# A change to a kernel

A Trainium2 kernel in raw Bass. Each change is traced through the code before it is run; then its result is given, and at the end why.

## The inputs

From the reference program:

~~~python
kernel_name = 'mk_cond_seq_d4_seqx_r2_5f41d9'
~~~

The reference program's inputs, by name, type and shape:

~~~text
x: float32 [2, 2048, 512]
cond_2048: float32 [2, 1024]
mask_BxS_ff1: float32 [2, 2048]
mask_BxS_ik0: int32 [2, 2048]
mask_BxSx1_fk1: float32 [2, 2048, 1]
L0_cond_ln_g: float32 [512]
L0_cond_ln_b: float32 [512]
L0_cond_ada_w: float32 [1536, 1024]
L0_cond_ada_b: float32 [1536]
L0_cond_in_proj_w: float32 [2048, 512]
L0_cond_conv_w: float32 [1024, 4]
L0_cond_conv_b: float32 [1024]
L0_cond_x_proj_w: float32 [96, 1024]
L0_cond_dt_proj_w: float32 [1024, 64]
L0_cond_dt_proj_b: float32 [1024]
L0_cond_A_log: float32 [1024, 16]
L0_cond_D_param: float32 [1024]
L0_cond_out_proj_w: float32 [512, 1024]
L1_cond_norm_w: float32 [512]
L1_cond_norm_b: float32 [512]
L1_cond_q_w: float32 [512, 512]
L1_cond_q_b: float32 [512]
L1_cond_k_w: float32 [512, 512]
L1_cond_k_b: float32 [512]
L1_cond_v_w: float32 [512, 512]
L1_cond_v_b: float32 [512]
L1_cond_emb_w: float32 [1024, 1024]
L1_cond_emb_b: float32 [1024]
L1_cond_sb_norm_w: float32 [512]
L1_cond_sb_norm_b: float32 [512]
L1_cond_out_w: float32 [512, 512]
L1_cond_out_b: float32 [512]
L2_cond_norm_scale: float32 [512]
L2_cond_norm_bias: float32 [512]
L2_cond_Wq: float32 [512, 512]
L2_cond_bq: float32 [512]
L2_cond_Wk: float32 [512, 512]
L2_cond_bk: float32 [512]
L2_cond_Wv: float32 [512, 512]
L2_cond_bv: float32 [512]
L2_cond_film_emb_W: float32 [1024, 1024]
L2_cond_film_emb_b: float32 [1024]
L2_cond_film_norm_scale: float32 [512]
L2_cond_film_norm_bias: float32 [512]
L2_cond_film_out_W: float32 [512, 512]
L2_cond_film_out_b: float32 [512]
L3_cond_ln_w: float32 [512]
L3_cond_ln_b: float32 [512]
L3_cond_Wq: float32 [512, 512]
L3_cond_bq: float32 [512]
L3_cond_Wk: float32 [512, 512]
L3_cond_bk: float32 [512]
L3_cond_Wv: float32 [512, 512]
L3_cond_bv: float32 [512]
L3_cond_W_emb: float32 [1024, 1024]
L3_cond_b_emb: float32 [1024]
L3_cond_ln2_w: float32 [512]
L3_cond_ln2_b: float32 [512]
L3_cond_W_out: float32 [512, 512]
L3_cond_b_out: float32 [512]
~~~

## The kernel

This version passes the check below. Parts that the changes do not touch are left out, as marked.

~~~python
from contextlib import ExitStack
import concourse.bass as bass
from concourse import mybir
F32 = mybir.dt.float32
F32R = mybir.dt.float32r
I32 = mybir.dt.int32
ACT = mybir.ActivationFunctionType
ALU = mybir.AluOpType
AX = mybir.AxisListType
P = 128
NB = 2
S = 2048
D = 512
KD = D // P
CH = 512
# ... lines 16 to 28 left out
        self.engine, self.sem, self.base, self.per, self.n = engine, sem, base, per, 0
# ... lines 30 to 38 left out
class Room:
# ... lines 40 to 42 left out
    def sb(self, name, shape, dt=F32):
        return self.ctx.enter_context(self.nc.sbuf_tensor(f"{self.stage}_{name}", shape, dt))
    def ps(self, name, shape, dt=F32):
        return self.ctx.enter_context(self.nc.psum_tensor(f"{self.stage}_{name}", shape, dt))
# ... lines 47 to 61 left out
def column(cols, name, first=0, count=None):
    at = 0
# ... lines 64 to 69 left out
    return bass.AP(tensor=vec.tensor, offset=vec.offset, ap=[[0, parts], [1, vec.shape[0]]])
# ... lines 71 to 81 left out
        self.keep, self.layer, self.w = keep, layer, w
        self.ps_row = banks[0:2]
        self.ps = banks[2][:, 0:2 * KD * NB].rearrange("p (t b) -> p t b", b=NB)
        self.row = r.sb(f"film{layer}_row", [NB, 2 * D])
# ... lines 86 to 93 left out
    for half in range(2):
# ... lines 95 to 101 left out
        mm = nc.tensor.transpose(f.ps[:, t, :], f.row[:, t * P:(t + 1) * P], f.keep["ident"][0:NB, 0:NB])
    mm.then_inc(f.made, 1)
def film_dve(nc, dve, f):
    _, bias, norm_w, norm_b = FILMS[f.layer]
    cols, col = f.keep["cols"], f.keep["film"][:, f.layer]
    on_batches = lambda v: v.unsqueeze(2).to_broadcast([P, KD, NB])
    for half in range(2):
# ... lines 109 to 111 left out
    for part in range(2):
        slot = part if f.layer else 1 - part
# ... lines 114 to 166 left out
def stage_mamba(nc, a, keep, out):
    with ExitStack() as ctx:
# ... lines 169 to 173 left out
        SLOTS = 3
        OUT_STEPS = [1, 4, 8, 11, 15, 18, 22, 25]
# ... lines 176 to 187 left out
        cols = keep["cols"]
# ... lines 189 to 218 left out
        bank = [r.ps(f"bank{i}", [P, CH]) for i in range(8)]
        ident, gate, neg_half = keep["ident"], keep["gate"], keep["neg_half"]
# ... lines 221 to 270 left out
        def _(pool):
# ... lines 272 to 278 left out
            def chunk(b, c, first, more):
                it = b * NC_B + c
                for i in range(CG):
# ... lines 282 to 284 left out
                    nc.gpsimd.tensor_tensor(hc[:, i % SLOTS, :, :], h[:, i % SLOTS, :, :],
                                            bc[:, N + g * G:N + (g + 1) * G, :], ALU.mult).then_inc(s["hc_done"], 1)
# ... lines 287 to 294 left out
        def _(act):
# ... lines 296 to 298 left out
            nc.scalar.activation(a_neg[:, :, :], a_log, ACT.Exp).then_inc(s["setup_done"], 1)
            act.wait_ge(s["setup_done"], 1)
            nc.scalar.activation(a_neg[:, :, :], a_neg[:, :, :], ACT.Copy, scale=-1.0).then_inc(s["setup_done"], 1)
            for half in range(2):
                nc.scalar.activation(pick[half * BC_ROWS:(half + 1) * BC_ROWS, :], ident[0:BC_ROWS, 0:BC_ROWS],
                                     ACT.Copy).then_inc(s["setup_done"], 1)
# ... lines 305 to 309 left out
            def start(b):
                act.wait_ge(s["turned"], b * NC_B * KD)
                for i, v in enumerate((fa, fb)):
                    nc.scalar.activation(film[:, i, :].unsqueeze(2), v[:, :, bass.ds(b, 1)], ACT.Copy).then_inc(s["film_set"], 1)
# ... lines 314 to 316 left out
            def chunk(b, c, first, more):
                it = b * NC_B + c
                own = Chain(act, s["own_act"], it, 2 * CT)
                for e in range(CT + 1):
                    if e < CT:
# ... lines 322 to 324 left out
                        nc.scalar.activation(x_ext[:, e % 2, CONV - 1:], bank[e % 4][:, :], ACT.Copy).then_inc(s["ext_copied"], 1)
# ... lines 326 to 331 left out
                nc.scalar.activation(dt_r[:, :], bank[6][0:RANK, :], ACT.Copy).then_inc(s["part_a_done"], 1)
                nc.scalar.activation(bc_parts[0:BC_ROWS, :], bank[6][RANK:RANK + BC_ROWS, :], ACT.Copy).then_inc(s["part_a_done"], 1)
# ... lines 334 to 348 left out
                for n in range(0, BC_ROWS, 2):
                    act.wait_ge(s["bc_mm"], it * BC_ROWS + n + 1)
                    nc.scalar.activation(bc[:, n, :], bank[n % 4][:, :], ACT.Copy).then_inc(s["bc_act_done"], 1)
                for i in range(CG):
# ... lines 353 to 355 left out
                    act.wait_ge(s["h_done"], it * CG + max(i - SLOTS + 1, 0))
                    for j in range(G):
                        n = g * G + j
                        last = nc.scalar.activation(da[i % SLOTS][:, j, :], dt[:, ct % 2, :], ACT.Exp, scale=a_neg[:, ct, n:n + 1])
                    last.then_inc(s["da_done"], 1)
# ... lines 361 to 373 left out
        def _(dve):
# ... lines 375 to 388 left out
            def add_residual(b, it, t):
                dve.wait_ge(s["out_mm"], it * TT + t + 1)
                nc.vector.tensor_tensor(bank[t][:, :], bank[t][:, :], gate[:, bass.ds(b, 1), :].rearrange("p a d -> p (a d)"),
                                        ALU.mult).then_inc(s["out_gated"], 1)
# ... lines 393 to 395 left out
            def normalise(it):
                dve.wait_ge(s["rstd_done"], it + 1)
                for t in range(TT):
                    last = nc.vector.tensor_scalar(x_in[:, t, :], x_in[:, t, :], mv[:, t, 0:1], rstd[:, t:t + 1],
                                                   ALU.subtract, ALU.mult)
                last.then_inc(s["x_normed"], 1)
# ... lines 402 to 406 left out
            def chunk(b, c, first, more):
# ... lines 408 to 410 left out
                for e in range(CT):
# ... lines 412 to 421 left out
                    for j in range(1, CONV):
                        own.wait()
                        last = nc.vector.scalar_tensor_tensor(out=conv[:, w, :], in0=x_ext[:, w, j:j + CH],
# ... lines 425 to 428 left out
                    last.then_inc(s["conv_done"], 1)
                dve.wait_ge(s["part_a_done"], it * 2 + 2)
                nc.vector.tensor_tensor(bc_parts[BC_ROWS:2 * BC_ROWS, :], bank[6][RANK:RANK + BC_ROWS, :],
                                        bc_parts[0:BC_ROWS, :].bitcast(F32), ALU.subtract).then_inc(s["part_b_done"], 1)
# ... lines 433 to 445 left out
                def drive(i):
# ... lines 447 to 453 left out
                    dve.wait_ge(s["hc_done"], it * CG + max(i - SLOTS + 1, 0))
                    if i >= SLOTS:
                        dve.wait_ge(own.sem, saved[i - SLOTS])
# ... lines 457 to 469 left out
                for i in range(CG):
# ... lines 471 to 478 left out
                    for j in range(G):
                        last = nc.vector.tensor_tensor_scan(h[:, i % SLOTS, j, :], da[i % SLOTS][:, j, :], h[:, i % SLOTS, j, :],
                                                            state[:, ct, g * G + j:g * G + j + 1], ALU.mult, ALU.add)
                    last.then_inc(s["h_done"], 1)
# ... lines 483 to 500 left out
        def _(pe):
# ... lines 502 to 521 left out
            def chunk(b, c, first, more):
# ... lines 523 to 545 left out
                for n in range(BC_ROWS):
                    if n >= 4:
                        done = s["bc_dve_done"] if n % 2 else s["bc_act_done"]
                        pe.wait_ge(done, it * N + n // 2 - 1)
                    nc.tensor.matmul(bank[n % 4][:, :], pick[:, n:n + 1].to_broadcast([2 * BC_ROWS, P]), bc_parts[:, :],
                                     start=True, stop=True).then_inc(s["bc_mm"], 1)
                for i in range(CG):
# ... lines 553 to 563 left out
                    if i in OUT_STEPS and not first:
                        t, half = divmod(OUT_STEPS.index(i), 2)
                        if t == 0 and half == 0:
                            pe.wait_ge(s["bc_act_done"], (it + 1) * N)
                            pe.wait_ge(s["bc_dve_done"], (it + 1) * N)
                        project_back(it - 1, t, half)
                    if i in Z_STEPS:
                        e = Z_STEPS.index(i)
                        if e == 0:
                            pe.wait_ge(s["wz_in"], (it + 1) * 16)
                            if first:
                                pe.wait_ge(s["bc_act_done"], (it + 1) * N)
                                pe.wait_ge(s["bc_dve_done"], (it + 1) * N)
                        if e < 2 and not first:
                            pe.wait_ge(s["out_done"], it * TT - TT + e + 1)
                        elif e >= 2:
# ... lines 580 to 596 left out
class Norm:
    def __init__(self, r, keep, banks=None):
# ... lines 599 to 604 left out
        self.bank = banks or [r.ps(f"norm_bank{i}", [P, CH]) for i in range(4)]
        self.ident, self.neg_half = keep["ident"], keep["neg_half"]
# ... lines 607 to 609 left out
def norm_load(sp, m, rows, it):
    sp.wait_ge(m.transposed, it * KD)
    sp.dma_start(m.x[:, :, :], rows[bass.ds(it * CH, CH), :].rearrange("(t p) d -> p t d", p=P)).then_inc(m.x_loaded, 16)
def norm_dve(nc, dve, m, own, it, src):
    for t in range(TT):
        last = nc.vector.bn_stats(m.stats[:, t, :], src(t))
    own.inc(last)
    own.wait()
    nc.vector.memset(m.var_eps[:, :], 0.0)
    for t in range(TT):
        last = nc.vector.bn_aggr(m.mv[:, t, :], m.stats[:, t, :])
    own.inc(last)
# ... lines 622 to 625 left out
    for t in range(TT):
        last = nc.vector.tensor_scalar(m.x[:, t, :], src(t), m.mv[:, t, 0:1], m.rstd[:, t:t + 1],
                                       ALU.subtract, ALU.mult)
    last.then_inc(m.x_normed, 1)
# ... lines 630 to 632 left out
def norm_pe(nc, pe, m, it, bank=None, read=None):
    pe.wait_ge(m.x_normed, it + 1)
    pe.wait_ge(m.turned, it * KD)
    for k in range(KD):
        if read:
            pe.wait_ge(*read(k))
        for t in range(TT):
            mm = nc.tensor.transpose((bank or m.bank)[k][:, t * P:(t + 1) * P], m.x[:, t, k * P:(k + 1) * P], m.ident[:, :])
        mm.then_inc(m.transposed, 1)
def norm_act(nc, act, m, it, func, scale, bias, bank=None):
# ... lines 643 to 645 left out
def take_film(nc, act, m, batch_film, film, b, film_set):
    act.wait_ge(m.turned, b * NC_B * KD)
    for i, v in enumerate(film):
        nc.scalar.activation(batch_film[:, i, :].unsqueeze(2), v[:, :, bass.ds(b, 1)], ACT.Copy).then_inc(film_set, 1)
# ... lines 650 to 656 left out
DH1 = D // H1
QT = S // P
NT = NB * QT
def stage_qkv(nc, a, keep, src, parts, mask_parts, v, spare):
    with ExitStack() as ctx:
# ... lines 662 to 671 left out
        bank = [r.ps(f"bank{i}", [P, CH]) for i in range(4)]
        w_in = [r.sem(f"w_in_{n}") for n in "qkv"]
        names = "small_in mask_done mask_stored v_mm v_biased v_done qk_mm full_done first_done second_done own_dve"
        s = {n: r.sem(n) for n in names.split()}
        stored = [r.sem(f"stored{i}") for i in range(2)]
        cols = keep["cols"]
        g, bvec = column(cols, "L1_cond_norm_w"), column(cols, "L1_cond_norm_b")
        qk_bias = [column(cols, "L1_cond_q_b"), column(cols, "L1_cond_k_b")]
# ... lines 680 to 682 left out
        films = [Film(r, keep, i + 1, spare[:, i * (QT // 2):(i + 1) * (QT // 2), :],
# ... lines 684 to 697 left out
        def _(pool):
            def chunk(it, c, more):
                for i in range(NQ):
                    which, mt = divmod(i, KD)
                    pool.wait_ge(s["second_done"], it * NQ + i + 1)
                    pool.dma_start(parts[which, :, mt * P:(mt + 1) * P, bass.ds(it * CH, CH)].rearrange("a p s -> p a s"),
# ... lines 704 to 709 left out
        def _(pe):
            def chunk(it, c, more):
# ... lines 712 to 719 left out
                for i in range(NQ):
                    which, mt = divmod(i, KD)
# ... lines 722 to 737 left out
        def _(act):
# ... lines 739 to 747 left out
            nc.scalar.activation(mrow_parts[:, 0, :], mrow[:, :], ACT.Copy).then_inc(s["mask_done"], 1)
# ... lines 749 to 751 left out
            with act.Fori(0, NB) as b:
                def chunk(it, c, more):
                    for t in range(TT):
                        act.wait_ge(s["v_biased"], it * TT + t + 1)
                        nc.scalar.activation(v[:, bass.ds(c * TT + t, 1), bass.ds(b * D, D)].rearrange("p a d -> p (a d)"),
                                             vb[:, t % 2, :], ACT.Copy,
                                             scale=mask[:, bass.ds(it * TT + t, 1)]).then_inc(s["v_done"], 1)
                    for i in range(NQ):
                        which, mt = divmod(i, KD)
# ... lines 761 to 766 left out
                        nc.scalar.activation(pair[:, i % 2, 0, :], full[:, i % 2, :], ACT.Copy).then_inc(s["first_done"], 1)
                    if more:
                        norm(it + 1)
                each_chunk(act, b, norm, chunk)
        @block.vector
        def _(dve):
            dve.wait_ge(s["small_in"], 48)
            nc.vector.tensor_scalar(mrow[:, :], mrow[:, :], 1e6, -1e6, ALU.mult, ALU.add).then_inc(s["mask_done"], 1)
            dve.wait_ge(s["mask_done"], 2)
            nc.vector.tensor_tensor(mrow_parts[:, 1, :], mrow[:, :], mrow_parts[:, 0, :].bitcast(F32), ALU.subtract).then_inc(s["mask_done"], 1)
            def norm(it):
                own = Chain(dve, s["own_dve"], it, DVE_NORM)
                dve.wait_ge(m.x_loaded, (it + 1) * 16)
                norm_dve(nc, dve, m, own, it, lambda t: m.x[:, t, :])
                own.end()
            def chunk(it, c, more):
                for t in range(TT):
                    dve.wait_ge(s["v_mm"], it * TT + t + 1)
                    dve.wait_ge(s["v_done"], it * TT + max(t - 1, 0))
                    nc.vector.tensor_tensor(vb[:, t % 2, :], bank[t % 2][:, :], v_b[:, :], ALU.add).then_inc(s["v_biased"], 1)
                for i in range(NQ):
                    dve.wait_ge(s["first_done"], it * NQ + i + 1)
                    nc.vector.tensor_tensor(pair[:, i % 2, 1, :], full[:, i % 2, :], pair[:, i % 2, 0, :].bitcast(F32),
                                            ALU.subtract).then_inc(s["second_done"], 1)
                    if i == NORM_AT and more:
                        norm(it + 1)
            with dve.Fori(0, NB) as b:
                each_chunk(dve, b, norm, chunk)
            for film in films:
                film_dve(nc, dve, film)
def stage_attention(nc, a, keep, parts, mask_parts, max_rows, v, y):
# ... lines 798 to 832 stand in the diff
            f = h * DH1
            at = bass.ds(b * S, S)
            part = lambda which, p: parts[which, p, bass.ds(f, DH1), at]
            sp.dma_start(k_st[slot][0:DH1, :].bitcast(F32), part(1, 0)).then_inc(s["stack_in"], 16)
            sp.dma_start(k_st[slot][DH1:2 * DH1, :].bitcast(F32), part(1, 1)).then_inc(s["stack_in"], 16)
            sp.dma_start(k_st[slot][2 * DH1:3 * DH1, :].bitcast(F32), part(1, 0)).then_inc(s["stack_in"], 16)
            sp.dma_start(k_st[slot][3 * DH1:3 * DH1 + 2, :].bitcast(F32), mask_parts[:, at]).then_inc(s["stack_in"], 16)
            sp.dma_start(q_st[slot][0:DH1, :].bitcast(F32), part(0, 0)).then_inc(s["stack_in"], 16)
            sp.dma_start(q_st[slot][DH1:2 * DH1, :].bitcast(F32), part(0, 0)).then_inc(s["stack_in"], 16)
            sp.dma_start(q_st[slot][2 * DH1:3 * DH1, :].bitcast(F32), part(0, 1)).then_inc(s["stack_in"], 16)
        NSTACK = 7
        def each_head(engine, head):
            head(0, 0, True, False)
            with engine.Fori(0, HEADS // 2 - 1) as i:
                head(2 * i + 1, 1, False, False)
                head(2 * i + 2, 0, False, False)
# ... lines 849 to 856 stand in the diff
                for slot in range(2):
                    hd = b * H1 + 2 * hp + slot
                    sp.wait_ge(s["stack_free"], hd + 2)
                    load_stacks(sp, b, 2 * hp + slot, slot)
                    sp.wait_ge(s["m_second"], hd + 1)
                    sp.dma_start(max_rows[slot].rearrange("a (q j) -> q a j", j=P), m_parts[:, :, :].bitcast(F32)).then_inc(s["m_stored"], 16)
                    sp.wait_ge(s["m_stored"], (hd + 1) * 16)
# ... lines 864 to 903 stand in the diff
                                 k_st[slot][0:ROWS_MAX, kc * CH:(kc + 1) * CH], start=True, stop=True).then_inc(s["max_mm"], 1)
            def turn_max(hd):
                pe.wait_ge(s["m_done"], hd + 1)
                nc.tensor.transpose(ps_max[0][0:QT, 0:P], m_all[:, :], keep["ident"][:, :]).then_inc(s["m_turned"], 1)
            def score_mm(hd, slot, st):
# ... lines 909 to 915 stand in the diff
                                          q_st[slot][0:ROWS, q0:q0 + CH], start=True, stop=True)
# ... lines 917 to 945 stand in the diff
                    if st + 1 < STEPS:
                        score_mm(hd, slot, st + 1)
# ... lines 948 to 979 stand in the diff
        def _(act):
            def first_part(hd):
                act.wait_ge(s["m_turned"], hd + 1)
                act.wait_ge(s["m_stored"], hd * 16)
                nc.scalar.activation(m_parts[:, 0, :], ps_max[0][0:QT, 0:P], ACT.Copy, scale=-1.0).then_inc(s["m_first"], 1)
# ... lines 985 to 1004 stand in the diff
        def _(dve):
            def reduce(hd, i):
                qt, kc = divmod(i, S // CH)
                dve.wait_ge(s["max_mm"], hd * NMAX + i + 1)
                nc.vector.tensor_reduce(mx[:, qt, kc:kc + 1], ps_max[i % 2][:, :], AX.X, ALU.max).then_inc(s["max_red"], 1)
            def all_max(hd):
                dve.wait_ge(s["max_red"], (hd + 1) * NMAX)
                dve.wait_ge(s["m_turned"], hd)
                nc.vector.tensor_reduce(m_all[:, :], mx[:, :, :], AX.X, ALU.max).then_inc(s["m_done"], 1)
            def second_part(hd):
                dve.wait_ge(s["m_first"], hd + 1)
# ... lines 1016 to 1052 stand in the diff
                    if NMAX - 1 in tiles:
# ... lines 1054 to 1066 stand in the diff
                reduce(0, i)
            all_max(0)
            second_part(0)
            each_head(dve, head)
def stage_out(nc, a, keep, film, w_name, b_name, y, src, out):
    with ExitStack() as ctx:
        r = Room(nc, ctx, f"out{film}")
        m = Norm(r, keep)
        w = r.sb("w", [P, KD, D])
        bias = r.sb("bias", [P, D])
        x_res = r.sb("x_res", [P, 4, D])
        bank = [r.ps(f"bank{i}", [P, CH]) for i in range(4)]
        batch_film = r.sb("batch_film", [P, 2, KD])
        names = "weights_in residual_in film_set o_mm biased out_done stored own_dve"
        s = {n: r.sem(n) for n in names.split()}
        fa, fb = keep["film"][:, film, 0], keep["film"][:, film, 1]
        film_3 = Film(r, keep, 3, r.sb("film3_w", [P, KC, 2 * D])[:, :, :], bank)
        block = ctx.enter_context(nc.Block())
        @block.sync
        def _(sp):
            sp.dma_start(w[:, :, :], a[w_name].rearrange("(k p) n -> p k n", p=P)).then_inc(s["weights_in"], 16)
            sp.dma_start(bias[:, :], row_on_all(a[b_name])).then_inc(s["weights_in"], 16)
            film_load(sp, film_3, a)
            with sp.Fori(0, NCH) as it:
                sp.wait_ge(s["stored"], it * 16 * TT)
                sp.dma_start(x_res[:, :, :], src[bass.ds(it * CH, CH), :].rearrange("(t p) d -> p t d", p=P)).then_inc(s["residual_in"], 16)
                for t in range(TT):
                    sp.wait_ge(s["out_done"], it * TT + t + 1)
                    sp.dma_start(out[bass.ds(it * CH + t * P, P), :], x_res[:, t, :]).then_inc(s["stored"], 16)
            sp.wait_ge(s["stored"], NCH * TT * 16)
# ... lines 1097 to 1101 left out
        def _(pe):
            pe.wait_ge(s["weights_in"], 32)
            def chunk(it, c, more):
                pe.wait_ge(m.turned, (it + 1) * KD)
                for t in range(TT):
# ... lines 1107 to 1110 left out
                    mm.then_inc(s["o_mm"], 1)
# ... lines 1112 to 1118 left out
        def _(act):
            with act.Fori(0, NB) as b:
                take_film(nc, act, m, batch_film, (fa, fb), b, s["film_set"])
                def norm(it):
                    act.wait_ge(s["o_mm"], it * TT)
# ... lines 1124 to 1126 left out
        def _(dve):
            dve.wait_ge(s["weights_in"], 32)
            with dve.Fori(0, NB) as b:
                def norm(it, c):
                    own = Chain(dve, s["own_dve"], it, DVE_NORM)
                    norm_dve(nc, dve, m, own, it, lambda t: y[:, bass.ds(c * TT + t, 1), bass.ds(b * D, D)].rearrange("p a d -> p (a d)"))
                    own.end()
                def chunk(it, c, more):
                    for t in range(TT):
                        dve.wait_ge(s["o_mm"], it * TT + t + 1)
# ... lines 1137 to 1144 left out
def stage_linear(nc, a, keep, layer, heads, names_of, int_mask, over_v, src, out):
    with ExitStack() as ctx:
        r = Room(nc, ctx, f"lin{layer}")
        dh = D // heads
        ident = keep["ident"]
        tb = [r.ps(f"turn_bank{i}", [P, CH]) for i in range(4)]
        mb = [r.ps(f"mm_bank{i}", [P, CH]) for i in range(4)]
# ... lines 1152 to 1157 left out
        v_all = r.sb("v_all", [P, QT, D])
# ... lines 1159 to 1176 left out
        names = ("small_in blocks_set mask_set q_mm q_biased q_max q_exp q_done q_turned qt_done k_mm k_done k_reduced v_mm "
                 "v_biased v_done mask_loaded mask_made kmax_done kexp_done k_scaled k_turned kn_act kn_dve kv_mm kv_done y_mm "
                 "o_mm biased out_done residual_in stored film_set own_dve own_norm own2_dve")
        s = {n: r.sem(n) for n in names.split()}
        cols = keep["cols"]
        g, bvec, k_bias = (column(cols, names_of[n]) for n in ("norm_w", "norm_b", "bk"))
# ... lines 1183 to 1189 left out
        def _(sp):
            with sp.Fori(0, NB) as b:
                def start(it):
# ... lines 1193 to 1195 left out
                    sp.dma_start(mask_row[:, :], row_on_all(mask_flat[bass.ds(it * CH, CH)])).then_inc(s["mask_loaded"], 16)
                each_chunk(sp, b, start, lambda it, c, more: start(it + 1) if more else None)
                for c in range(NC_B):
                    it = b * NC_B + c
                    sp.wait_ge(s["stored"], it * 16)
                    sp.dma_start(x_res[:, :, :], src[bass.ds(it * CH, CH), :].rearrange("(t p) d -> p t d", p=P)).then_inc(s["residual_in"], 16)
                    sp.wait_ge(s["out_done"], (it + 1) * TT)
                    sp.dma_start(out[bass.ds(it * CH, CH), :].rearrange("(t p) d -> p t d", p=P), x_res[:, :, :]).then_inc(s["stored"], 16)
# ... lines 1204 to 1216 left out
        def _(pe):
            with pe.Fori(0, NB) as b:
# ... lines 1219 to 1221 left out
                def chunk(it, c, more):
# ... lines 1223 to 1246 left out
                    for k in range(KD):
                        pe.wait_ge(m1.turned, (it + 1) * KD + (k + 1 if more else 0))
                        for t in range(TT):
                            mm = nc.tensor.transpose(tb[k][:, t * P:(t + 1) * P], q[:, t, k * P:(k + 1) * P], ident[:, :])
# ... lines 1251 to 1254 left out
                pe.wait_ge(s["v_done"], (b + 1) * QT)
# ... lines 1256 to 1258 left out
                def turn_k(tt):
                    if tt >= 4:
                        pe.wait_ge(s["kn_dve" if tt % 2 else "kn_act"], b * (QT // 2) + tt // 2 - 1)
                    for mt in range(KD):
                        mm = nc.tensor.transpose(tb[tt % 4][:, mt * P:(mt + 1) * P], k_t[:, mt, tt * P:(tt + 1) * P], ident[:, :])
# ... lines 1264 to 1266 left out
                for tt in range(QT):
                    if tt + 2 < QT:
                        turn_k(tt + 2)
                    pe.wait_ge(s["kn_dve" if tt % 2 else "kn_act"], b * (QT // 2) + tt // 2 + 1)
                    for mt in range(KD):
                        k_part = kn[:, tt % 4, mt * P:(mt + 1) * P]
                        v_part = v_all[:, tt, mt * P:(mt + 1) * P]
                        mm = nc.tensor.matmul(mb[0][:, mt * P:(mt + 1) * P], v_part if over_v else k_part,
                                              k_part if over_v else v_part, start=(tt == 0 and mt == 0),
                                              stop=(tt == QT - 1), skip_group_check=True)
# ... lines 1277 to 1287 left out
                for c in range(NC_B):
# ... lines 1289 to 1293 left out
                    for t in range(TT):
# ... lines 1295 to 1297 left out
                        mm.then_inc(s["o_mm"], 1)
        @block.scalar
        def _(act):
# ... lines 1301 to 1306 left out
            with act.Fori(0, NB) as b:
# ... lines 1308 to 1310 left out
                def chunk(it, c, more):
                    act.wait_ge(s["q_max"], it + 1)
                    nc.scalar.activation(q[:, :, :], q[:, :, :], ACT.Exp).then_inc(s["q_exp"], 1)
                    act.wait_ge(s["kv_mm"], b * QT)
                    for t in range(TT):
                        act.wait_ge(s["v_biased"], it * TT + t + 1)
                        nc.scalar.activation(v_all[:, bass.ds(c * TT + t, 1), :].rearrange("p a d -> p (a d)"), vb[:, t % 2, :], ACT.Copy,
                                             scale=mask_col[:, bass.ds(it * TT + t, 1)]).then_inc(s["v_done"], 1)
                    if more:
                        norm(it + 1)
                    for k in range(KD):
                        act.wait_ge(s["q_turned"], it * KD + k + 1)
                        nc.scalar.activation(q_t[:, k, bass.ds(c * CH, CH)], tb[k][:, :], ACT.Copy).then_inc(s["qt_done"], 1)
# ... lines 1324 to 1328 left out
                for tt in range(0, QT, 2):
                    act.wait_ge(s["k_turned"], b * QT + tt + 1)
                    if tt >= 4:
                        act.wait_ge(s["kv_mm"], b * QT + tt - 3)
                    nc.scalar.activation(kn[:, tt % 4, :], tb[tt % 4][:, :], ACT.Copy).then_inc(s["kn_act"], 1)
                take_film(nc, act, m2, batch_film, (fa, fb), b, s["film_set"])
                for c in range(NC_B):
                    it = b * NC_B + c
                    act.wait_ge(s["o_mm"], it * TT)
# ... lines 1338 to 1340 left out
        def _(dve):
# ... lines 1342 to 1347 left out
            with dve.Fori(0, NB) as b:
# ... lines 1349 to 1353 left out
                def chunk(it, c, more):
# ... lines 1355 to 1357 left out
                    if int_mask:
                        nc.vector.tensor_scalar(mask_add[:, :], mask_row[:, :], 1.0, -3.0e38, ALU.is_equal, ALU.mult).then_inc(s["mask_made"], 1)
                    else:
                        nc.vector.tensor_scalar(mask_add[:, :], mask_row[:, :], 1e6, -1e6, ALU.mult, ALU.add).then_inc(s["mask_made"], 1)
# ... lines 1362 to 1370 left out
                    nc.vector.tensor_tensor(heads_view, heads_view, wide(q_red), ALU.subtract).then_inc(s["q_max"], 1)
                    for t in range(TT):
# ... lines 1373 to 1375 left out
                        if t == 1:
# ... lines 1377 to 1381 left out
                            nc.vector.tensor_tensor(heads_view, heads_view, wide(q_den), ALU.mult).then_inc(s["q_done"], 1)
# ... lines 1383 to 1389 left out
                    for mt in range(KD):
                        dve.wait_ge(s["k_done"], it * KD + mt + 1)
                        nc.vector.tensor_reduce(k_maxes[:, mt, bass.ds(c, 1)], k_t[:, mt, bass.ds(c * CH, CH)], AX.X, ALU.max).then_inc(s["k_reduced"], 1)
# ... lines 1393 to 1399 left out
                nc.vector.tensor_scalar(k_max[:, :], k_max[:, :], -1.0, None, ALU.mult).then_inc(s["kmax_done"], 1)
# ... lines 1401 to 1403 left out
                for mt in range(KD if over_v else 0):
                    nc.vector.tensor_scalar(k_t[:, mt, :], k_t[:, mt, :], k_rec[:, mt:mt + 1], None, ALU.mult).then_inc(s["k_scaled"], 1)
                for tt in range(1, QT, 2):
                    dve.wait_ge(s["k_turned"], b * QT + tt + 1)
                    if tt >= 4:
                        dve.wait_ge(s["kv_mm"], b * QT + tt - 3)
                    nc.vector.tensor_copy(kn[:, tt % 4, :], tb[tt % 4][:, :]).then_inc(s["kn_dve"], 1)
                dve.wait_ge(s["kv_mm"], (b + 1) * QT)
                own.wait()
                for mt in range(KD):
                    nc.vector.scalar_tensor_tensor(out=kv[:, mt, :], in0=mb[0][:, mt * P:(mt + 1) * P],
                                                   scalar=1.0 if over_v else k_rec[:, mt:mt + 1],
                                                   in1=blocks[:, :], op0=ALU.mult, op1=ALU.mult).then_inc(s["kv_done"], 1)
# ... lines 1417 to 1421 left out
                for c in range(NC_B):
# ... lines 1423 to 1425 left out
                    for t in range(TT):
                        dve.wait_ge(s["o_mm"], it * TT + t + 1)
# ... lines 1428 to 1439 left out
        def sb(name, shape):
            return ctx.enter_context(nc.sbuf_tensor(name, shape, F32))
        def dram(name, shape):
            return nc.dram_tensor(name, shape, F32, kind="Internal").ap()
        keep = {"cols": sb("cols", [P, NCOLS]),
                "film": sb("film", [P, NB * 2, 2, KD, NB]),
                "silu": sb("silu", [P, KC, NB]),
                "gate": sb("gate", [P, NB, D]),
                "ident": sb("ident", [P, P]),
                "neg_half": sb("neg_half", [P, TT])}
# ... lines 1450 to 1493 left out
~~~

## The check

Each version is built for the chip and then run in the instruction-level simulator with its race detector on. The run must end, and the outputs must be finite and agree with the reference within bounds. A version can fail by a data race, a semaphore race, a deadlock, NaN or inf, wrong values, a read of memory that it has not written, or a refusal by the build. The simulator fills memory that was never written with NaN and refuses most reads of bytes that still belong to an earlier tile.

## Change 1, to the kernel above

~~~diff
--- before.py
+++ after.py
@@ -798,35 +798,35 @@
     with ExitStack() as ctx:
         r = Room(nc, ctx, "attn")
         ROWS_MAX, ROWS = 3 * DH1 + 2, 3 * DH1 + 4
-        VW = 2 * DH1 + 1
+        VW = DH1 + 1
         HALF = S // 2
         STEPS = 2 * QT
         NMAX = QT * (S // CH)
-        FIRST_MAX, MAX_STEPS = 3, 25
-        TURN_MAX, TURN_0 = 28, 30
+        FIRST_MAX, MAX_STEPS = 5, 22
+        TURN_MAX = 28
+        COPY_O, TURN_O, READ_O = 1, 2, 3
         BUILD_V = 4
         HEADS = NB * H1
         JT = HALF // P
-        SLOTS = 3
-        DVE_COLS = 448
+        SLOTS = 4
+        COL = 64
         q_st = [r.sb(f"q_stack{i}", [ROWS, S], F32R) for i in range(2)]
         k_st = [r.sb(f"k_stack{i}", [ROWS, S], F32R) for i in range(2)]
         prob = [r.sb(f"prob{i}", [P, HALF]) for i in range(SLOTS)]
-        prob_a = [r.sb(f"prob_a{i}", [P, HALF], F32R) for i in range(2)]
-        prob_b = [r.sb(f"prob_b{i}", [P, HALF], F32R) for i in range(2)]
         mx = r.sb("mx", [P, QT, S // CH])
         m_all = r.sb("m_all", [P, QT])
         m_parts = r.sb("m_parts", [QT, 2, P], F32R)
-        rden = r.sb("rden", [P, JT, 1])
-        v_h = [r.sb(f"v_h{i}", [P, QT, VW], F32R) for i in range(2)]
-        fold = r.sb("fold", [VW, DH1 + 1])
-        o_t = r.sb("o_t", [VW, HALF])
+        rden = r.sb("rden", [P, 2, JT // 2, 1])
+        v_h = [r.sb(f"v_h{i}", [P, QT, VW]) for i in range(2)]
+        o_t = [r.sb(f"o_t{i}", [P, CH]) for i in range(2)]
         ps_max = [r.ps(f"ps_max{i}", [P, CH]) for i in range(2)]
         ps_s = [r.ps(f"ps_s{i}", [P, HALF]) for i in range(2)]
-        ps_o = r.ps("ps_o", [P, HALF])
-        o_nat = ps_max[1][:, 0:JT * (DH1 + 1)].rearrange("p (j e) -> p j e", e=DH1 + 1)
-        names = ("stack_free stack_in max_in max_mm max_red m_done m_turned m_first m_second m_stored s_mm a_done "
-                 "b_done_pool b_done_dve o_mm o_copied o_turned o_read v_first v_copied fold_set own_dve")
+        ps_o = [r.ps(f"ps_o{i}", [P, CH]) for i in range(2)]
+        TALL = COL + VW
+        o_nat = [t[:, :].rearrange("p (t e) -> p t e", e=P) for t in ps_o]
+        o_by_col = [t[:, :].rearrange("p (t c e) -> p c t e", c=2, e=COL) for t in ps_o]
+        names = ("stack_free stack_in max_in max_mm max_red m_done m_turned m_first m_second m_stored s_mm exp_done "
+                 "o_mm o_copied o_turned o_read v_copied own_dve")
         s = {n: r.sem(n) for n in names.split()}
         block = ctx.enter_context(nc.Block())
         def load_stacks(sp, b, h, slot):
@@ -849,8 +849,8 @@
             head(HEADS - 1, 1, False, True)
         def max_tiles(st):
             return [i for i in range(NMAX) if FIRST_MAX + i * MAX_STEPS // NMAX == st]
-        def slot_free(hd, st):
-            return hd * STEPS + (st - SLOTS + 1 if st >= SLOTS else min(st, 1) - 1)
+        def some(count):
+            return not isinstance(count, int) or count > 0
         @block.sync
         def _(sp):
             with sp.Fori(0, NB) as b, sp.Fori(0, H1 // 2) as hp:
@@ -864,40 +864,22 @@
                     sp.dma_start(q_st[slot][3 * DH1 + 2:ROWS, :].bitcast(F32), max_rows[slot]).then_inc(s["max_in"], 16)
         @block.gpsimd
         def _(pool):
-            def first_v(hd, slot):
-                nc.gpsimd.tensor_copy(v_h[slot][:, :, 0:DH1], v[:, :, bass.ds(hd * DH1, DH1)]).then_inc(s["v_first"], 1)
-            def second_v(hd, slot):
-                nc.gpsimd.tensor_tensor(v_h[slot][:, :, DH1:2 * DH1], v[:, :, bass.ds(hd * DH1, DH1)], v_h[slot][:, :, 0:DH1].bitcast(F32),
-                                        ALU.subtract).then_inc(s["v_copied"], 1)
+            def take_v(hd, slot):
+                nc.gpsimd.tensor_copy(v_h[slot][:, :, 0:DH1], v[:, :, bass.ds(hd * DH1, DH1)]).then_inc(s["v_copied"], 1)
             def head(hd, slot, first, last):
-                for st in range(STEPS):
-                    if st == BUILD_V and not last:
-                        pool.wait_ge(s["o_mm"], hd * STEPS)
-                        first_v(hd + 1, 1 - slot)
-                        pool.wait_ge(s["v_first"], hd + 2)
-                    pool.wait_ge(s["a_done"], hd * STEPS + st + 1)
-                    if not (first and st < 2):
-                        pool.wait_ge(s["o_mm"], hd * STEPS + st - 1)
-                    nc.gpsimd.tensor_tensor(prob_b[st % 2][:, CH:], prob[st % SLOTS][:, CH:],
-                                            prob_a[st % 2][:, CH:].bitcast(F32), ALU.subtract).then_inc(s["b_done_pool"], 1)
-                    nc.gpsimd.tensor_tensor(prob_b[st % 2][:, DVE_COLS:CH], prob[st % SLOTS][:, DVE_COLS:CH],
-                                            prob_a[st % 2][:, DVE_COLS:CH].bitcast(F32), ALU.subtract).then_inc(s["b_done_pool"], 1)
-                    if st == BUILD_V and not last:
-                        second_v(hd + 1, 1 - slot)
+                if not last:
+                    pool.wait_ge(s["o_mm"], hd * STEPS)
+                    take_v(hd + 1, 1 - slot)
             for slot in range(2):
-                nc.gpsimd.memset(v_h[slot][:, :, 2 * DH1:VW].bitcast(F32), 1.0)
-            first_v(0, 0)
-            pool.wait_ge(s["v_first"], 1)
-            second_v(0, 0)
+                nc.gpsimd.memset(v_h[slot][:, :, DH1:VW], 1.0)
+            take_v(0, 0)
             each_head(pool, head)
         @block.tensor
         def _(pe):
-            def max_mm(hd, slot, i, first=False):
+            def max_mm(hd, slot, i):
                 if i == 0:
                     pe.wait_ge(s["stack_in"], (hd + 1) * NSTACK * 16)
                     pe.wait_ge(s["m_second"], hd)
-                    if not first:
-                        pe.wait_ge(s["o_read"], (hd - 1) * 2)
                 pe.wait_ge(s["max_red"], hd * NMAX + max(i - 1, 0))
                 qt, kc = divmod(i, S // CH)
                 nc.tensor.matmul(ps_max[i % 2][:, :], q_st[slot][0:ROWS_MAX, qt * P:(qt + 1) * P],
@@ -909,7 +891,7 @@
                 half, kt = divmod(st, QT)
                 if st == 0:
                     pe.wait_ge(s["max_in"], (hd + 1) * 16)
-                pe.wait_ge(s["a_done"], hd * STEPS + max(st - 1, 0))
+                pe.wait_ge(s["exp_done"], hd * STEPS + max(st - 1, 0))
                 for c in range(2):
                     q0 = half * HALF + c * CH
                     mm = nc.tensor.matmul(ps_s[st % 2][:, c * CH:(c + 1) * CH], k_st[slot][0:ROWS, kt * P:(kt + 1) * P],
@@ -917,29 +899,22 @@
                     if st == 0 and c == 0:
                         mm.then_inc(s["stack_free"], 1)
                 mm.then_inc(s["s_mm"], 1)
-            def pv_mm(hd, slot, st, c):
+            def pv_mm(hd, slot, st):
                 half, kt = divmod(st, QT)
-                if st == 0 and c == 0:
+                if st == 0:
                     pe.wait_ge(s["v_copied"], hd + 1)
-                if kt == 0:
-                    pe.wait_ge(s["o_copied"], hd * 4 + (c + 1 if half else 0))
-                pe.wait_ge(s["a_done"], hd * STEPS + st + 1)
-                cols = slice(c * CH, (c + 1) * CH)
-                nc.tensor.matmul(ps_o[0:VW, cols], v_h[slot][:, kt, :], prob_a[st % 2][:, cols], start=(kt == 0), stop=False)
-            def pv_rest(hd, slot, st, c):
-                half, kt = divmod(st, QT)
-                cols = slice(c * CH, (c + 1) * CH)
-                pe.wait_ge(s["b_done_pool"], (hd * STEPS + st) * 2 + (1 if c else 2))
-                if not c:
-                    pe.wait_ge(s["b_done_dve"], hd * STEPS + st + 1)
-                mm = nc.tensor.matmul(ps_o[0:VW, cols], v_h[slot][:, kt, :], prob_b[st % 2][:, cols],
-                                      start=False, stop=(kt == QT - 1))
-                if not c:
-                    mm.then_inc(s["o_mm"], 1)
-            def turn_o(done):
+                if kt == 0 and some(hd * 2 + half - 1):
+                    pe.wait_ge(s["o_read"], hd * 2 + half - 1)
+                pe.wait_ge(s["exp_done"], hd * STEPS + st + 1)
+                for c in range(2):
+                    mm = nc.tensor.matmul(ps_o[half][c * COL:c * COL + VW, :], v_h[slot][:, kt, :],
+                                          prob[st % SLOTS][:, c * CH:(c + 1) * CH], start=(kt == 0), stop=(kt == QT - 1))
+                mm.then_inc(s["o_mm"], 1)
+            def turn_o(done, half):
                 pe.wait_ge(s["o_copied"], (done + 1) * 2)
-                for j in range(JT):
-                    mm = nc.tensor.matmul(o_nat[:, j, :], o_t[:, j * P:(j + 1) * P], fold[:, :], start=True, stop=True)
+                for t in range(CH // P):
+                    mm = nc.tensor.transpose(o_nat[half][:, t, 0:TALL], o_t[half][0:TALL, t * P:(t + 1) * P],
+                                             keep["ident"][0:TALL, 0:TALL])
                 mm.then_inc(s["o_turned"], 1)
             def head(hd, slot, first, last):
                 for st in range(STEPS):
@@ -948,32 +923,26 @@
                     elif not last:
                         score_mm(hd + 1, 1 - slot, 0)
                     tiles = [] if last else max_tiles(st)
-                    if st == 2 and not first:
-                        turn_o(hd * 2 - 1)
-                    before = (hd, slot, st - 1) if st else (hd - 1, 1 - slot, STEPS - 1)
-                    for j in range(4):
-                        if j < 3:
-                            for i in tiles[j:j + 1]:
-                                max_mm(hd + 1, 1 - slot, i)
-                        if st or not first:
-                            if j < 2:
-                                pv_mm(*before, j)
-                            else:
-                                pv_rest(*before, 3 - j)
+                    for i in tiles[:2]:
+                        max_mm(hd + 1, 1 - slot, i)
+                    if st:
+                        pv_mm(hd, slot, st - 1)
+                    elif not first:
+                        pv_mm(hd - 1, 1 - slot, STEPS - 1)
+                    for i in tiles[2:]:
+                        max_mm(hd + 1, 1 - slot, i)
+                    if st == TURN_O and not first:
+                        turn_o(hd * 2 - 1, 1)
+                    if st == QT + TURN_O:
+                        turn_o(hd * 2, 0)
                     if st == TURN_MAX and not last:
                         turn_max(hd + 1)
-                    if st == TURN_0:
-                        turn_o(hd * 2)
                 if last:
-                    for c in range(2):
-                        pv_mm(hd, slot, STEPS - 1, c)
-                    for c in (1, 0):
-                        pv_rest(hd, slot, STEPS - 1, c)
-                    turn_o(hd * 2 + 1)
+                    pv_mm(hd, slot, STEPS - 1)
+                    turn_o(hd * 2 + 1, 1)
             for i in range(NMAX):
-                max_mm(0, 0, i, True)
+                max_mm(0, 0, i)
             turn_max(0)
-            pe.wait_ge(s["fold_set"], 1)
             score_mm(0, 0, 0)
             each_head(pe, head)
         @block.scalar
@@ -985,20 +954,11 @@
             def head(hd, slot, first, last):
                 for st in range(STEPS):
                     act.wait_ge(s["s_mm"], hd * STEPS + st + 1)
-                    if not (first and st < SLOTS):
-                        act.wait_ge(s["b_done_pool"], slot_free(hd, st) * 2)
-                        act.wait_ge(s["b_done_dve"], slot_free(hd, st))
-                    nc.scalar.activation(prob[st % SLOTS][:, :], ps_s[st % 2][:, :], ACT.Exp)
-                    if not (first and st < 2):
-                        act.wait_ge(s["o_mm"], hd * STEPS + st - 1)
-                    nc.scalar.activation(prob_a[st % 2][:, :], ps_s[st % 2][:, :], ACT.Exp).then_inc(s["a_done"], 1)
+                    if some(hd * STEPS + st - SLOTS + 1):
+                        act.wait_ge(s["o_mm"], hd * STEPS + st - SLOTS + 1)
+                    nc.scalar.activation(prob[st % SLOTS][:, :], ps_s[st % 2][:, :], ACT.Exp).then_inc(s["exp_done"], 1)
                     if st == TURN_MAX and not last:
                         first_part(hd + 1)
-            ident = keep["ident"]
-            nc.scalar.activation(fold[0:DH1, 0:DH1], ident[0:DH1, 0:DH1], ACT.Copy)
-            nc.scalar.activation(fold[DH1:2 * DH1, 0:DH1], ident[DH1:2 * DH1, DH1:2 * DH1], ACT.Copy)
-            nc.scalar.activation(fold[0:2 * DH1, DH1:DH1 + 1], ident[0:2 * DH1, 2 * DH1:VW], ACT.Copy)
-            nc.scalar.activation(fold[2 * DH1:VW, :], ident[2 * DH1:VW, DH1:2 * DH1 + 1], ACT.Copy).then_inc(s["fold_set"], 1)
             first_part(0)
             each_head(act, head)
         @block.vector
@@ -1016,37 +976,31 @@
                 nc.vector.scalar_tensor_tensor(out=m_parts[:, 1, :], in0=ps_max[0][0:QT, 0:P], scalar=-1.0,
                                                in1=m_parts[:, 0, :].bitcast(F32), op0=ALU.mult, op1=ALU.subtract
                                                ).then_inc(s["m_second"], 1)
-            def copy_o(steps_done, done):
-                dve.wait_ge(s["o_mm"], steps_done)
-                if not (isinstance(done, int) and done == 0):
-                    dve.wait_ge(s["o_turned"], done)
+            def copy_o(done, half):
+                dve.wait_ge(s["o_mm"], (done + 1) * QT)
+                if some(done - 1):
+                    dve.wait_ge(s["o_turned"], done - 1)
                 for c in range(2):
-                    nc.vector.tensor_copy(o_t[:, c * CH:(c + 1) * CH], ps_o[0:VW, c * CH:(c + 1) * CH]).then_inc(s["o_copied"], 1)
+                    at = slice(c * COL, c * COL + VW)
+                    nc.vector.tensor_copy(o_t[half][at, :], ps_o[half][at, :]).then_inc(s["o_copied"], 1)
             def normalise(hd, half, done):
                 dve.wait_ge(s["o_turned"], done + 1)
                 dve.wait_ge(s["o_read"], done)
-                nc.vector.reciprocal(rden[:, :, :], o_nat[:, :, DH1:DH1 + 1]).then_inc(s["own_dve"], 1)
+                nc.vector.reciprocal(rden[:, :, :, :], o_by_col[half][:, :, :, DH1:VW]).then_inc(s["own_dve"], 1)
                 dve.wait_ge(s["own_dve"], done + 1)
-                nc.vector.tensor_tensor(y[:, half * JT:(half + 1) * JT, bass.ds(hd * DH1, DH1)], o_nat[:, :, 0:DH1],
-                                        rden[:, :, :].to_broadcast([P, JT, DH1]), ALU.mult).then_inc(s["o_read"], 1)
-            def what_is_left(hd, st):
-                dve.wait_ge(s["a_done"], hd * STEPS + st + 1)
-                if not (isinstance(hd, int) and hd == 0 and st < 2):
-                    dve.wait_ge(s["o_mm"], hd * STEPS + st - 1)
-                nc.vector.tensor_tensor(prob_b[st % 2][:, 0:DVE_COLS], prob[st % SLOTS][:, 0:DVE_COLS],
-                                        prob_a[st % 2][:, 0:DVE_COLS].bitcast(F32), ALU.subtract).then_inc(s["b_done_dve"], 1)
+                nc.vector.tensor_tensor(y[:, half * JT:(half + 1) * JT, bass.ds(hd * DH1, DH1)].rearrange("p (c t) e -> p c t e", c=2),
+                                        o_by_col[half][:, :, :, 0:DH1], rden[:, :, :, :].to_broadcast([P, 2, JT // 2, DH1]),
+                                        ALU.mult).then_inc(s["o_read"], 1)
             def head(hd, slot, first, last):
                 for st in range(STEPS):
-                    if st:
-                        what_is_left(hd, st - 1)
-                    elif not first:
-                        what_is_left(hd - 1, STEPS - 1)
-                    if st == 1 and not first:
-                        copy_o(hd * STEPS, hd * 2 - 1)
-                    if st == 2 and not first:
+                    if st == COPY_O and not first:
+                        copy_o(hd * 2 - 1, 1)
+                    if st == READ_O and not first:
                         normalise(hd - 1, 1, hd * 2 - 1)
-                    if st == QT + 1:
-                        copy_o(hd * STEPS + QT, hd * 2)
+                    if st == QT + COPY_O:
+                        copy_o(hd * 2, 0)
+                    if st == QT + READ_O:
+                        normalise(hd, 0, hd * 2)
                     tiles = [] if last else max_tiles(st)
                     for i in tiles:
                         reduce(hd + 1, i)
@@ -1054,13 +1008,11 @@
                         all_max(hd + 1)
                     if st == TURN_MAX and not last:
                         second_part(hd + 1)
-                    if st == TURN_0 + 1:
-                        normalise(hd, 0, hd * 2)
                 if last:
-                    what_is_left(hd, STEPS - 1)
-                    copy_o(HEADS * STEPS, hd * 2 + 1)
+                    copy_o(hd * 2 + 1, 1)
                     normalise(hd, 1, hd * 2 + 1)
             for t in range(2):
+                nc.vector.memset(o_t[t][:, :], 0.0)
                 nc.vector.memset(q_st[t][3 * DH1:ROWS, :].bitcast(F32), 1.0)
                 nc.vector.memset(k_st[t][3 * DH1:ROWS, :].bitcast(F32), 1.0).then_inc(s["stack_free"], 1)
             for i in range(NMAX):
~~~

### Trace

1. Hunks in order.
- Allocation: `VW = DH1 + 1`, `SLOTS = 4`, `COL = 64`, `TALL = COL + VW`. `prob_a`, `prob_b` and `fold` go; `v_h` becomes F32. `o_t` and `ps_o` become two [128, 512] tiles each, and `o_nat`, `o_by_col` now view `ps_o`. `exp_done` replaces `a_done`.
- `slot_free` gives way to `some`.
- Pool: only `take_v` and the memset of the ones column remain.
- PE `max_mm`: the `o_read` wait goes.
- `score_mm`: waits on `exp_done`.
- `pv_mm`: two fp32 matmuls at partitions 0 and 64 of `ps_o[half]`; `turn_o` transposes back into that bank.
- PE `head`: new order, `fold_set` wait gone.
- ACT: one Exp per step, guarded by `o_mm`.
- DVE: `copy_o`, `normalise`, the schedule, and a memset of `o_t`.

2. Constants. H1 is left out. The passing code starts engine operands at `3 * DH1` with `ROWS = 3 * DH1 + 4` at most 128, which fits DH1 = 32. Then VW = 33, TALL = 97, QT = 16, STEPS = 32, NMAX = 64, JT = 8, HEADS = 32. PSUM banks: `ps_max` 2, `ps_s` 4, `ps_o` 2, total 8 as before. SBUF gains one `prob` (4 KiB) and loses four 4 KiB tiles.

3. Do the two groups in one bank clear each other's bits? Group c=0 writes partitions 0..32 (quadrants 0, 1), group c=1 writes 64..96 (quadrants 2, 3), each with `start=(kt == 0)`. The Trainium skill, PSUM page, states that a first matmul clears bits only on the quadrants it writes and that groups in different quadrants are independent. The output start 64 is a permitted column position, and both use rows 0..127, so these are column tiles, which may share a bank. The fp32 transposes set bits again, and the next `start` clears them.

4. Max tiles. `5 + i * 22 // 64`: i = 0, 1, 2 give step 5, i = 63 gives 5 + 21 = 26. PE issues `tiles[:2]` and `tiles[2:]`, covering all of them. `all_max` runs at DVE step 26, before `turn_max` at 28. The dropped `o_read` wait protected `o_nat` in `ps_max[1]`; the view has moved to `ps_o`, so that bank now holds max scores only, guarded by `max_red`.

5. `prob` slots. With n = hd·32 + st, ACT overwrites the slot of n−4 after `o_mm >= n - 3`, which is `pv_mm(n-4)` complete, since `o_mm` rises once per step. 32 is a multiple of 4, so slots continue across heads. For n = 0..3 the count is at most 0 and `some` skips; n = 4 waits for 1. `score_mm` waits `exp_done >= hd*32 + max(st-1, 0)`: for st = 5 that frees `ps_s[1]` from step 3; for st = 0 all earlier Exps are done. PE step st issues score st+1, needing Exp st−1, and pv st−1, needing the same Exp; that Exp needs only score st−1 and pv st−5, both issued earlier. No cycle forms.

6. `v_h`. `take_v(hd+1, 1-slot)` waits `o_mm >= hd*32`, when all matmuls of head hd−1 have read that slot. `pv_mm` at st 0 waits `v_copied >= hd + 1`. The ones column is memset without an increment, ahead of `take_v(0, 0)` on the same queue, on disjoint columns, each core on its own partitions; PE reaches it only through the increment of that later instruction.

7. `ps_o[half]` life cycle, done = 2·hd + half. `copy_o` waits `o_mm >= (done+1)*16`: done 0 needs 16, issued at PE step 16. `turn_o` waits `o_copied >= (done+1)*2`, both copies. `normalise` waits `o_turned >= done+1`. The next group in this bank, done+2, waits `o_read >= hd*2 + half - 1`, which for done 2 is 1, the multiply of done 0. For done 0 and 1 the wait is skipped on fresh banks. `o_t[half]` reuse: `o_turned >= done - 1`, the transposes of done−2. Last head: done 63, `o_mm >= 1024`, `o_copied >= 128`, `o_turned >= 64`; all are reached. `rden` is rewritten after `o_read >= done`.

8. Cycle between PE and DVE? DVE step 17 `copy_o` needs pv 15 from PE step 16, whose max tiles wait on reductions of DVE steps up to 16. PE step 18 issues its max tiles, then `turn_o`, which needs that copy. DVE step 19 `normalise` needs this turn and precedes `reduce` of step 19. Every wait points backward. For half 1: copy at step 1 needs pv 31 from PE step 0, turn at 2, normalise at 3, and pv 16 at PE step 17 needs it. `pv_mm(hd, 0)` at PE step 1 needs the normalise at DVE step 19 of the previous head.

9. Layout. Transpose t puts `o_t[0:97, t*128:(t+1)*128]` into columns t·128 .. t·128+96. `o_by_col` addresses column t·128 + c·64 + e: e 0..31 values, e = 32 the denominator, highest offset 96, inside the 97 written. Query index is c·512 + t·128 + p, tile j = c·4 + t, matching `(c t)` on `y`. Rows 33..63 of `o_t` are zero from `nc.vector.memset(o_t[t][:, :], 0.0)`, so no NaN enters the transpose. Copies start at partitions 0 and 64 on both sides. Each DVE instruction has one PSUM input and three free dimensions. fp32 products replace the split float32r sum with no loss of precision.

10. Is the memset of `o_t` ordered before `copy_o` and the transposes? The memsets come before the `k_st` memset carrying `stack_free`, at most 2 from these. SP waits `stack_free >= hd + 2`, loads, PE waits `stack_in`, and `reduce(0, 0)` on DVE waits `max_mm`. The first copy and transpose lie far down this chain. The `o_t` memset has no increment of its own, and relies on the later one on the same FIFO queue, two instructions on.

11. Register-valued `hd`: inside `Fori`, `some` returns true, and hd ≥ 1 keeps counts positive: smallest are `done - 1` = 0 at done 1 (a wait for 0, met at once) and n−3 = 29. Each new semaphore has a single incrementing engine.

12. Weighing. No certain fault appears. The riskiest new access is the group restart in `ps_o[half]` over the transposed result, closed by `pe.wait_ge(s["o_read"], hd * 2 + half - 1)`. Remaining doubt lies in the acceptance of a 33-partition fp32 output at partition 64, two open groups in one bank, and a 97-row transpose, on which the printed lines show no violation. The forecast is a pass.

Verdict before the run: it passes the check (chance of passing: 70 in 100).

### Result

The version passed the check. It also gave the right result on a Trainium2 chip.

## Why change 1 passed

A near version failed with a data race:

~~~text
PsumBankConflict: PSUM bank conflict (core 0): PE WRITE(attn_ps_o0) and the earlier PE WRITE(attn_ps_o0) both use PSUM bank 6, partitions 0-31, and nothing orders them: the earlier instruction is PE instruction #3090 and engine PE is only synchronized with PE instructions through #3082. PSUM collision: two Tensor Engine matmuls from different row tiles (stationary operands at SBUF partitions 0 and 64, tiling mode 64x128) write the same PSUM bank quadrant (partitions 0-127 and 0-127) without ordering. The PE array runs different row tiles of one tiling mode concurrently; on trn2 this is NRT error 1004 (PSUM_COLLISION) at 4 or more fp32 columns per matmul and silently wrong sums at 1-2 columns [cut]
~~~

From that version to this one (the hunks that bear on the fault; 2 others are left out):

~~~diff
--- before.py
+++ after.py
@@ -823,5 +823,7 @@
         ps_s = [r.ps(f"ps_s{i}", [P, HALF]) for i in range(2)]
         ps_o = [r.ps(f"ps_o{i}", [P, CH]) for i in range(2)]
-        o_nat = [t[:, 0:JT * VW].rearrange("p (j e) -> p j e", e=VW) for t in ps_o]
+        TALL = COL + VW
+        o_nat = [t[:, :].rearrange("p (t e) -> p t e", e=P) for t in ps_o]
+        o_by_col = [t[:, :].rearrange("p (t c e) -> p c t e", c=2, e=COL) for t in ps_o]
         names = ("stack_free stack_in max_in max_mm max_red m_done m_turned m_first m_second m_stored s_mm exp_done "
                  "o_mm o_copied o_turned o_read v_copied own_dve")
@@ -911,8 +913,7 @@
             def turn_o(done, half):
                 pe.wait_ge(s["o_copied"], (done + 1) * 2)
-                for j in range(JT):
-                    c, part = divmod(j, CH // P)
-                    at = slice(c * COL, c * COL + VW)
-                    mm = nc.tensor.transpose(o_nat[half][:, j, :], o_t[half][at, part * P:(part + 1) * P], keep["ident"][at, at])
+                for t in range(CH // P):
+                    mm = nc.tensor.transpose(o_nat[half][:, t, 0:TALL], o_t[half][0:TALL, t * P:(t + 1) * P],
+                                             keep["ident"][0:TALL, 0:TALL])
                 mm.then_inc(s["o_turned"], 1)
             def head(hd, slot, first, last):
@@ -1011,4 +1013,5 @@
                     normalise(hd, 1, hd * 2 + 1)
             for t in range(2):
+                nc.vector.memset(o_t[t][:, :], 0.0)
                 nc.vector.memset(q_st[t][3 * DH1:ROWS, :].bitcast(F32), 1.0)
                 nc.vector.memset(k_st[t][3 * DH1:ROWS, :].bitcast(F32), 1.0).then_inc(s["stack_free"], 1)
~~~

The weakest place is `turn_o`, where several TensorE writes go into one PSUM bank with no semaphore between them. The deciding rule comes from the Trainium skill, "PSUM — Partial Sum Buffer": different column tiles may write one bank at the same time, while different row tiles need software ordering. The message states the same row-tile rule.

The near version issued 8 transposes from `o_t[half][at, ...]`, with `at` starting at partition 0 for j = 0..3 and at 64 for j = 4..7. These are two row tiles, both writing partitions 0-127 of `attn_ps_o0`, with one `o_copied` wait before the loop and none inside it. The message names stationary operands at partitions 0 and 64; the pair is likely one transpose of each group. Disjoint output columns do not help. At 33 fp32 columns, the message points to error 1004 (not run on a chip).

This version issues 4 transposes of `o_t[half][0:TALL, t * P:(t + 1) * P]`. All start at partition 0 and cover 97 rows, so only one row tile writes the bank. They also read rows 33..63, which `copy_o` never writes, and `nc.vector.memset(o_t[t][:, :], 0.0)` defines them (removal not run). The two `pv_mm` groups share the stationary operand and write at partitions 0 and 64 (they also read different columns of `prob`), so they are column tiles in separate quadrants.

The trace in hindsight. The forecast was right, but the trace never tested the transposes of `turn_o` against the row-tile rule. Steps 3 and 7 supported the forecast: column tiles, the `o_read` wait.

Step 5, "needs only score st−1 and pv st−5", is false for Exp 29. It also queues behind `first_part`, which waits on `m_turned` and `m_stored`; `turn_max` at step 28 is earlier, so no cycle forms. Its "PE step st issues score st+1, needing Exp st−1" is false at step 31: the next head's first score waits for `exp_done` at `(hd + 1) * STEPS`, which is Exp 31; that Exp needs score 31 and pv 27, both issued earlier. Step 9, "three free dimensions", is false for the `copy_o` copies, which have one.

Step 2 inferred DH1 = 32 with H1 left out. The result settles all three doubts of step 12: the output at partition 64, two open groups, and the 97-row transpose.

To carry over. When a change packs results at different partition offsets and sends several matmuls or transposes into one PSUM bank, compare the start partitions of their SBUF operands: different row tiles of one tiling mode that write the same bank quadrant need ordering (a wait or an explicit drain), separate banks, or a rewrite to one row tile as here, while different output quadrants do not. If one taller transpose replaces them, check who writes the gap rows it now reads.
